# A change to a kernel

A Trainium2 kernel in raw Bass. Each change is traced through the code before it is run; then its result is given, and at the end why.

## The inputs

From the reference program:

~~~python
kernel_name = 'mk_adaln_ffn_d2_seqx_r8_e472f6'
~~~

The reference program's inputs, by name, type and shape:

~~~text
x: float32 [32, 128, 128]
cond_1024: float32 [32, 128]
L0_cond_gate_w: float32 [384, 4]
L0_cond_gate_b: float32 [4]
L0_cond_time_w: float32 [128, 8]
L0_cond_time_b: float32 [8]
L0_cond_ew1: float32 [4, 128, 512]
L0_cond_eb1: float32 [4, 512]
L0_cond_ew2: float32 [4, 512, 128]
L0_cond_eb2: float32 [4, 128]
L0_cond_sw1: float32 [128, 512]
L0_cond_sb1: float32 [512]
L0_cond_sw2: float32 [512, 128]
L0_cond_sb2: float32 [128]
L0_ffn_w_router: float32 [128, 8]
L0_ffn_w_gating: float32 [128, 8]
L0_ffn_w_gate: float32 [8, 128, 512]
L0_ffn_w_up: float32 [8, 128, 512]
L0_ffn_w_down: float32 [8, 512, 128]
L1_cond_W_router: float32 [8, 256]
L1_cond_router_bias: float32 [8]
L1_cond_s_w1: float32 [2, 256, 128]
L1_cond_s_w3: float32 [2, 256, 128]
L1_cond_s_w2: float32 [2, 128, 256]
L1_cond_r_w1: float32 [8, 128, 128]
L1_cond_r_w2: float32 [8, 128, 128]
L1_ffn_U1: float32 [128, 32]
L1_ffn_V1: float32 [32, 512]
L1_ffn_b1: float32 [512]
L1_ffn_U2: float32 [512, 32]
L1_ffn_V2: float32 [32, 128]
L1_ffn_b2: float32 [128]
~~~

## The kernel

This version passes the check below. Parts that the changes do not touch are left out, as marked.

~~~python
from contextlib import ExitStack
import concourse.bass as bass
from concourse import mybir
ALU = mybir.AluOpType
ACT = mybir.ActivationFunctionType
F32 = mybir.dt.float32
F32R = mybir.dt.float32r
AX = mybir.AxisListType.X
P = 128
NB = 32
NT = NB * P
BLK = 512
NBLK = NT // BLK
SEG = (0, 42, 86, 128)
LATE = NBLK - 3
LAG = 5
NH = LAG + 1
NS = 6
NG = 3
NZ = 4
NO = 2
WARM = 2
SM = {}
_at = 0
for _name, _n in [("gw", 12), ("tw", 8), ("wrx", 8), ("wrt", 8), ("rw", 16), ("gb", 4), ("tb", 8), ("rb", 8),
                  ("sb1", 4), ("sb2", 1), ("b1", 4), ("b2", 1), ("cond", 32), ("desc8", 8),
                  ("group", 13), ("m2", 1), ("slot", 80), ("odd", 68), ("below", 20), ("upto", 160), ("tri32", 32), ("sample", 128),
                  ("ident", 128), ("ones", 128)]:
    SM[_name] = (_at, _at + _n)
    _at += _n
SMALL = _at
SOON = SM["m2"][1]
AW = 1024
BW = 1536
UP = 2048
DN = 1536
FW = 1184
BIG = 3e38
FULL, SMALL_GROUPS, WIDE = 12, 8, 2
NGRP = FULL + SMALL_GROUPS
NPAIR = 4 * NGRP
def group_order():
    rows = [(4 * i, 4 if i < FULL else 2 if i < NGRP - WIDE else 3, i) for i in range(NGRP)]
    of = {"F": rows[:FULL], "H": rows[FULL:NGRP - WIDE], "T": rows[NGRP - WIDE:]}
    return [of[c].pop(0) for c in "HFFFHFTFFHFTFFHFFHFH"]
def group_slots():
    slots = [4 * i + j + 1 for i in range(FULL) for j in range(4)]
    for i in range(SMALL_GROUPS):
        a = 4 * FULL + 2 * i + 1
        slots += [a, a + 1, a + 4 if i >= SMALL_GROUPS - WIDE else -1, -1]
    return slots
GROUPS = group_order()
FRONT = 6
UROW = 1024 + 4
DROW = 1024 + 1 + P
NR = 3
LOW = slice(64, 96)
class Item:
    def __init__(self, kind, blk, ex, f, last):
        self.kind, self.blk, self.ex, self.f, self.last = kind, blk, ex, f, last
        self.cols = GROUPS[blk][1] * P if kind == "G" else BLK
        self.whole = kind == "F" and (f % 2 == 1 and (blk, f) != (NBLK - 1, 3) if blk >= LATE else (blk, f) in ((0, 1), (2, 1)))
        self.inplace = kind in "AG"
        self.border = ex if kind == "R" and blk % 2 == 1 and blk < NBLK - 1 else 0
        self.later = self.border == 6 or (kind, blk, ex) == ("R", NBLK - 1, 5)
class Order:
    def __init__(self, sem):
        self.sem, self.at = sem, {}
    def add(self, key):
        self.at[key] = len(self.at) + 1
    def of(self, key):
        return self.sem, self.at[key]
def plan():
    items = []
    for blk in range(FRONT):
        items += [Item("A", blk, 0, f, f == 3) for f in range(4)]
    for g in range(NGRP):
        items += [Item("G", g, 0, f, f == 3) for f in range(4)]
    for blk in range(FRONT, NBLK):
        items += [Item("A", blk, 0, f, f == 3) for f in range(4)]
    for ex in range(8):
        for blk in range(NBLK):
            items += [Item("B", blk, ex, f, f == 3) for f in range(4)]
    def shared(blk):
        return [Item("S", blk, f // 2, f % 2, False) for f in range(4)]
    def routed(blk):
        return [Item("R", blk, e, 0, e == 7) for e in range(8)]
    def final(blk):
        return [Item("F", blk, 0, f, f == 3) for f in range(4)]
    for b in range(0, NBLK, 2):
        items += shared(b) + shared(b + 1)
        for f in (b - 2, b - 1):
            if 0 <= f < LATE:
                items += final(f)
        items += routed(b) + routed(b + 1)
    for b in range(LATE, NBLK):
        items += final(b)
    return items
def bc(ap, axis, shape):
    return ap.unsqueeze(axis).to_broadcast(shape)
def build(nc, x_d, small_d, pack_d, wa_d, wb_d, wc_d, wf_d, scr_d, wup_d, wdown_d, out_d):
    with ExitStack() as ctx:
        def sb(name, shape, dt=F32, c=None):
            return (c or ctx).enter_context(nc.sbuf_tensor(name, shape, dt))
        def sem(name):
            return ctx.enter_context(nc.semaphore(name))
        XT = sb("XT", [P, NBLK, BLK])
        XHL = sb("XHL", [P, NBLK, 2, BLK], F32R)
        XH, XL = XHL[:, :, 0, :], XHL[:, :, 1, :]
        XSAMPLE = XT[:, :, :].rearrange("p b n -> p (b n)").rearrange("p (s t) -> p s t", t=P)
        sm = sb("sm", [P, SMALL])
        WBH0 = sb("WBH0", [P, BW], F32R)
        WBL0 = sb("WBL0", [P, BW], F32R)
        ST = sb("ST", [P, 2, BW])
        CWB = sb("CWB", [P, 2, 4 * BLK])
        HH = sb("HH", [P, NH, BLK], F32R)
        HL = sb("HL", [P, NH, BLK], F32R)
        TMP = sb("TMP", [P, 2, BLK])
        CB = sb("CB", [P, 2, BLK])
        LR = sb("LR", [P, NB, 16])
        TP = sb("TP", [P, NB, 8])
        Gs = sb("Gs", [P, 3, NB])
        Wseg = sb("Wseg", [P, 3, 4])
        WR = sb("WR", [P, 2, 8], F32R)
        RZ = sb("RZ", [P, 2, 224], F32R)
        small4 = sb("small4", [P, 16, 4])
        pairs = sb("pairs", [P, 2, 4, NPAIR])
        wide4 = sb("wide4", [P, 9, 4])
        WP = sb("WP", [P, NPAIR])
        index = sb("index", [P, NGRP, 9], mybir.dt.int32)
        sc = sb("sc", [P, NB])
        q0 = sb("q0", [P, 256])
        q1 = sb("q1", [P, 128])
        q2 = sb("q2", [P, 256])
        q3 = sb("q3", [P, 256])
        q4 = sb("q4", [P, 128])
        r0 = sb("r0", [P, 32])
        r1 = sb("r1", [P, 32])
        r2 = sb("r2", [P, 32])
        actx = ctx.enter_context(ExitStack())
        GX = sb("GX", [P, NR, BLK], F32, actx)
        GHL = sb("GHL", [P, 2, 2, BLK], F32R, actx)
        AC = sb("AC", [P, NB + 4, P], F32, actx)
        WAS = sb("WAS", [P, 2, 2, 512], F32R, actx)
        GWU = sb("GWU", [P, NR, UROW], F32R, actx)
        GWD = sb("GWD", [P, NR, DROW], F32R, actx)
        WM = sb("WM", [P, 2, BLK], F32, actx)
        actx.close()
        Hf = sb("Hf", [P, NS, BLK])
        FOLD = sb("FOLD", [P, 12, 32])
        WBH1 = sb("WBH1", [P, BW], F32R)
        WBL1 = sb("WBL1", [P, BW], F32R)
        WCH = sb("WCH", [P, UP], F32R)
        WCL = sb("WCL", [P, UP], F32R)
        V2S = sb("V2S", [P, P], F32R)
        V1S = sb("V1S", [P, BLK], F32R)
        Sg = sb("Sg", [P, NG, BLK])
        WD = sb("WD", [P, 12, 4, 32], F32R)
        U2S = sb("U2S", [P, 4, 4, 32], F32R)
        U2F = sb("U2F", [P, BLK])
        PH = sb("PH", [P, BLK], F32R)
        PS = sb("PS", [P, 2, BLK], F32R)
        QS = sb("QS", [P, BLK], F32R)
        ps = [ctx.enter_context(nc.psum_tensor(f"ps{i}", [P, BLK], F32)) for i in range(8)]
        WBH, WBL = [WBH0, WBH1], [WBL0, WBL1]
        zb, ob, ab = ps[0:NZ], ps[NZ:NZ + NO], ps[NZ + NO:8]
        def S(name):
            return sm[:, SM[name][0]:SM[name][1]]
        def col(name, i=0):
            a = SM[name][0] + i
            return sm[:, a:a + 1]
        f_x = [sem(f"f_x{i}") for i in range(NBLK)]
        f_sm, f_sm2, f_pack = sem("f_sm"), sem("f_sm2"), sem("f_pack")
        f_st = [sem("f_st0"), sem("f_st1")]
        f_wa = [sem(f"f_wa{i}") for i in range(5)]
        f_tile, f_tile2 = sem("f_tile"), sem("f_tile2")
        s_tile_hi, s_tile_lo = sem("s_tile_hi"), sem("s_tile_lo")
        f_scr = [[sem(f"f_scr{i}{g}") for g in range(2)] for i in range(2)]
        f_cw = [sem("f_cw0"), sem("f_cw1")]
        f_first = [sem(f"f_first{i}") for i in range(NBLK)]
        f_wex = [sem(f"f_wex{i}") for i in range(4)]
        f_gx, f_gu, f_gd = [[sem(f"{n}{i}") for i in range(NR)] for n in ("f_gx", "f_gu", "f_gd")]
        f_gate = [[sem(f"f_gate{p}{i}") for i in range(8)] for p in range(2)]
        f_u2 = sem("f_u2")
        f_out = [sem(f"f_out{i}") for i in range(NBLK)]
        s_zero = sem("s_zero")
        s_warm = sem("s_warm")
        s_z = sem("s_z")
        s_down = sem("s_down")
        s_small = sem("s_small")
        s_act = sem("s_act")
        s_prod = sem("s_prod")
        s_gated = sem("s_gated")
        s_hi_act, s_hi_dve = sem("s_hi_act"), sem("s_hi_dve")
        s_lo_dve, s_lo_pool = sem("s_lo_dve"), sem("s_lo_pool")
        s_wa_hi, s_wa_lo, s_wa0_lo = sem("s_wa_hi"), sem("s_wa_lo"), sem("s_wa0_lo")
        s_w_hi, s_w_lo, s_u2 = sem("s_w_hi"), sem("s_w_lo"), sem("s_u2")
        s_fold, s_wd = sem("s_fold"), sem("s_wd")
        s_x_hi, s_x_lo0, s_x_lo, s_x_end = sem("s_x_hi"), sem("s_x_lo0"), sem("s_x_lo"), sem("s_x_end")
        s_a_hi, s_a_lo = sem("s_a_hi"), sem("s_a_lo")
        s_g_hi, s_g_lo = sem("s_g_hi"), sem("s_g_lo")
        s_b_hi, s_b_lo = sem("s_b_hi"), sem("s_b_lo")
        s_fin, s_acc = sem("s_fin"), sem("s_acc")
        s_ab, s_ph, s_ps = sem("s_ab"), sem("s_ph"), sem("s_ps")
        s_chain, s_gp, s_ein, s_exp, s_q4, s_tanh = [sem(n) for n in ("s_chain", "s_gp", "s_ein", "s_exp", "s_q4",
                                                                      "s_tanh")]
        s_max = sem("s_max")
        s_odds, s_power, s_score = sem("s_odds"), sem("s_power"), sem("s_score")
        s_gw, s_wr = sem("s_gw"), sem("s_wr")
        s_rz, s_four = sem("s_rz"), sem("s_four")
        s_seg, s_sel, s_pairs, s_past, s_index, s_wm = [sem(n) for n in ("s_seg", "s_sel", "s_pairs", "s_past", "s_index",
                                                                         "s_wm")]
        items = plan()
        slots = len(items) + LAG + 20
        for k, it in enumerate(items):
            if it:
                it.k = k
        real = [it for it in items if it]
        for n, it in enumerate(real):
            it.n = n
        pos = {(it.kind, it.blk, it.ex, it.f): it for it in real}
        downs = {}
        for it in real:
            near = {1: 1, 2: 1, 3: 2}.get(it.f, 0) if it.kind == "G" and it.blk == NGRP - 1 else 0
            it.d = it.k + LAG - near
            downs.setdefault(it.d, []).append(it)
        def done(kind, blk, ex, f):
            return pos[kind, blk, ex, f].d
        t_g = done("G", NGRP - 1, 0, 3)
        t_a = [max(t_g, done("A", b, 0, 3)) for b in range(NBLK)]
        t_b = [done("B", b, 7, 3) for b in range(NBLK)]
        t_c = [done("R", b, 7, 0) for b in range(NBLK)]
        t_f = [done("F", b, 0, 3) for b in range(NBLK)]
        def when(times, after=0):
            return {t + after: b for b, t in enumerate(times)}
        split_a = {t_g + t: b for b, t in enumerate((4, 5, 6, 7, 9, 12, 13, 14))}
        route_a = {t_g + 5: (0,), t_g + 6: (1, 2), t_g + 7: (3,)}
        logit_a = {t + 1: v[-1] // 4 for t, v in route_a.items() if v[-1] % 4 == 3}
        lag_b = [t + (4 if b % 4 == 3 else 5) for b, t in enumerate(t_b)]
        split_b, route_b, logit_b = when(t_b, 2), when(lag_b[:4]), when(lag_b[:4], 1)
        four = {t_g + 16: "A", lag_b[7]: "B"}
        four_copy = {t + 1: v for t, v in four.items()}
        four_turn, four_logit = [{t + i + (v == "B"): v for t, v in four.items()} for i in (2, 3)]
        build_rz = {pos["G", 10, 0, 3].k: "A", pos["B", 0, 2, 0].k + 7: "B"}
        soft_a = {t_g + 8: 0, t_g + 20: 1}
        soft_at = {}
        for t, g in soft_a.items():
            for step, slot in ((0, 0), (2, 1), (3, 1), (4, 2), (5, 3), (6, 3 + g)):
                soft_at.setdefault(t + slot, []).append((g, step))
        exp_a = {t + 1: g for t, g in soft_a.items()}
        pick = [[lag_b[3] + 1 + i for i in (0, 1, 2, 3, 4, 5, 6, 7, 9, 10)],
                [pos["S", 2, 0, 0].k + i for i in (-1, 0, 1, 2, 3, 4, 5, 6, 11, 12)]]
        pick_at = {}
        for g in range(2):
            for i, t in enumerate(pick[g]):
                pick_at[t] = g, i
        soft_b = {pick[0][0]: 0}
        odds = pick[1][0] - 10
        turn_step = [6, 7]
        turn_a = {t + turn_step[g]: g for t, g in soft_a.items()}
        turned_a = {t + turn_step[g] + 1: g for t, g in soft_a.items()}
        turn_b, turned_b = {pick[g][8]: g for g in range(2)}, {pick[g][9]: g for g in range(2)}
        low_rank = when(t_c, 1)
        first_f = pos["F", 0, 0, 2].k
        read_q, last_mm, add_y = when(t_f, 1), when(t_f, 5), when(t_f, 6)
        split_wa = {1 + 2 * j: (1 + j // 2, j % 2) for j in range(8)}
        spilled = {}
        for t, (i, h) in split_wa.items():
            spilled.setdefault(t + 2, []).append((i, h))
        first_load = 19
        split_x, split_x4, high_x4 = {0: (2, 3), 17: (5,)}, 12, 9
        g_in, g_best, g_top, g_exp, g_sort, g_odd, g_count, g_key, g_past, g_table = 10, 9, 10, 12, 12, 11, 12, 14, 16, 18
        g_count2, g_key2, g_index, g_sum, g_gate, g_both, g_gates, g_weight = 13, 15, 17, 20, 21, 22, 24, 25
        split_end = {pos["G", g, 0, 2].k: s for g, s in ((2, (6, 0)), (3, (6, 1)), (7, (7, 0)), (8, (7, 1)))}
        split_g = {pos["G", g - 1, 0, {1: 1, 2: 2}.get(g, 0)].k if g else pos["G", 0, 0, 0].k - 1: g for g in range(NGRP)}
        first_b = [pos["B", 0, ex, 0].k for ex in range(8)]
        text = first_b[2]
        fill_b = {pos["G", 8, 0, 0].k: 0, first_b[0] + LAG + 10: 1}
        fill_b |= {first_b[ex - 1] + 2: ex for ex in range(2, 8)}
        split_wb = {t + 7 + k: (ex, k) for t, ex in fill_b.items() if ex for k in range(3)}
        split_wb |= {pos["G", g, 0, 2].k: (0, k) for k, g in enumerate((12, 13, 15))}
        c0 = first_b[1] + LAG + 12
        fill_c = {c0: 0, c0 + 1: 1, c0 + 4: 2, c0 + 6: 3}
        split_wc = {c0 + 2: (0, 0), c0 + 3: (0, 512), c0 + 4: (1, 0), c0 + 5: (1, 512)}
        split_v1, stack_u2, split_v2 = c0 + 9, c0 + 10, c0 + 11
        whole_u2 = split_v2 + 1
        fold, folded = c0 + 13, c0 + 14
        read = {}
        for it in real:
            if it.last and it.kind in "AGB":
                late = {("B", 0, 0): 4, ("B", 4, 0): 2}.get((it.kind, it.blk, it.ex), 0)
                read.setdefault(it.d + late, []).append(it)
        z_users = []
        for k in range(slots):
            if k < len(items) and items[k]:
                it = items[k]
                it.z = []
                for j in range(2 if it.kind in "BS" else 1):
                    it.z.append(len(z_users))
                    z_users.append((it, j))
        n_prod, n_gated = {}, {}
        hi, lo = {}, {}
        n_hi_act = n_hi_dve = n_lo_dve = n_lo_pool = 0
        for it in real:
            if it.kind in "BS":
                n_prod[it.n] = len(n_prod) + 1
            if it.kind == "R":
                n_gated[it.n] = len(n_gated) + 1
            if it.whole:
                it.hi_act = it.lo_pool = False
                lo[it.n] = s_down, it.n + 1
                continue
            end = (it.kind, it.blk, it.f) == ("F", NBLK - 1, 3)
            turn = (it.kind, it.ex, it.f) == ("S", 1, 1) and it.blk in (3, 5)
            it.hi_act = end or (it.kind in "BS" and not turn) or (it.kind in "AG" and (it.k != 0 if it.k < 20 else it.k % 4 != 0)) or (
                it.kind == "F" and it.blk < LATE and it.k % 2 == 1) or (it.kind == "R" and it.ex % 4 != 3)
            it.lo_pool = (it.kind == "B" and it.k % 4 in ((1, 3) if it.ex == 7 and it.blk > 2 else (1,))) or (
                it.kind == "F" and (end or (it.blk, it.f) == (LATE + 1, 0) if it.blk >= LATE else it.k % 2 == 1)) or (
                it.kind == "R" and it.ex % 4 != 1 and (it.blk, it.ex) != (NBLK - 1, 7)) or (it.kind == "S" and it.blk // 2 == 1 and not turn)
            if it.hi_act:
                n_hi_act += 1
                hi[it.n] = s_hi_act, n_hi_act
            else:
                n_hi_dve += 1
                hi[it.n] = s_hi_dve, n_hi_dve
            if it.lo_pool:
                n_lo_pool += 1
                lo[it.n] = s_lo_pool, n_lo_pool
            else:
                n_lo_dve += 1
                lo[it.n] = s_lo_dve, n_lo_dve
        def hidden(it):
            if it.kind in "AGF":
                return s_act, it.n + 1
            return (s_gated, n_gated[it.n]) if it.kind == "R" else (s_prod, n_prod[it.n])
        def hidden_place(it):
            return zb[it.z[0] % NZ][:, 0:it.cols] if it.inplace else Hf[:, it.n % NS, :]
        def z_free(z):
            it, j = z_users[z]
            if it.kind == "R":
                return s_gated, n_gated[it.n]
            if it.inplace:
                return lo[it.n]
            return (s_act, it.n + 1) if j == 0 else (s_prod, n_prod[it.n])
        def sg_free(it):
            n = it.n - NG
            while n >= 0:
                if real[n].kind in "BS":
                    return hidden(real[n])
                n -= NG
            return None
        units = {}
        for it in real:
            if it.kind != "F":
                key = (it.kind, it.blk, it.ex) if it.kind in "AGB" else ("C", it.blk)
                it.new = key not in units
                it.u = units.setdefault(key, len(units))
            else:
                it.new = it.f == 0
        n_units_ab = NBLK + NGRP + 8 * NBLK
        def o_free(u):
            return (s_fin, u + 1) if u < n_units_ab else (s_ps, u - n_units_ab + 1)
        t_of = {}
        for it in real:
            if it.kind in "GB" and it.last:
                t_of[it.kind, it.blk, it.ex] = len(t_of)
        def acc_done(t):
            return s_acc, sum(GROUPS[g][1] for g in range(min(t + 1, NGRP))) + max(0, t + 1 - NGRP)
        def acc_a(b):
            return acc_done(NGRP - 1) if b < FRONT else (s_fin, pos["A", b, 0, 3].u + 1)
        ab_of, ab_done = {}, Order(s_ab)
        small = Order(s_small)
        ph = Order(s_ph)
        w_hi, w_lo = Order(s_w_hi), Order(s_w_lo)
        scr_slots = {}
        for k in range(slots):
            if k == g_in:
                ab_of["gl"] = len(ab_of)
                small.add("gl")
            if k == g_sort:
                ab_of["t"] = len(ab_of)
                small.add("sort")
            if k == g_table:
                small.add("table")
            if k == g_gates:
                small.add("gates")
            if k == g_weight:
                ab_done.add("t")
            if k == text + 2:
                ab_of["text"] = len(ab_of)
                small.add("text")
            if k == text + 4:
                ab_done.add("text")
            for g in range(2):
                if k == (odds if g else pick[0][0]):
                    ab_of["pick", g] = len(ab_of)
            if k == fold:
                ab_of["fold"] = len(ab_of)
                small.add("fold")
            if k == folded:
                ab_done.add("fold")
            for layer, route, logit, turn, turned in (("A", route_a, logit_a, turn_a, turned_a),
                                                      ("B", route_b, logit_b, turn_b, turned_b)):
                if k in route and layer == "B":
                    ab_of[layer, route[k]] = len(ab_of)
                    small.add((layer, route[k]))
                if k in route and layer == "A":
                    for b in route[k]:
                        if b % 4 == 0:
                            ab_of["A", "half", b // 4] = len(ab_of)
                        small.add((layer, b))
                if k in turn:
                    ab_of[layer, "turn", turn[k]] = len(ab_of)
                    small.add((layer, "turn", turn[k]))
                if k in logit:
                    ab_done.add((layer, 4 * logit[k] + 3 if layer == "A" else logit[k]))
                if k in turned:
                    ab_done.add((layer, "turn", turned[k]))
                    scr_slots[layer, turned[k]] = k
            if k in four:
                ab_of[four[k], "four", 1] = len(ab_of)
                small.add((four[k], "four"))
            if k in four_turn:
                ab_of[four_turn[k], "logits", 1] = len(ab_of)
# ... lines 425 to 451 left out
        def ab_bank(key):
            return ab[ab_of[key] % 2]
# ... lines 454 to 466 left out
        def out_place(b):
            return CB[:, b % 2, :] if b < NBLK - 2 else Sg[:, b % 2, :]
        def q_bank(b):
            if b == NBLK - 1:
                return ob[(pos["R", b, 7, 0].u + 1) % NO]
            return ab_bank(("Q", b))
        def pick_place(g):
            v = lambda a: a.rearrange("p (t e) -> p t e", e=8)
            return [v(ab_bank(("pick", g))[:, i * 128:i * 128 + 128]) for i in range(3)]
        def ph_free(key):
            before = [k for k, v in ph.at.items() if v == ph.at[key] - 1]
            if not before:
                return None
            return (s_ps, before[0][1] + 1) if before[0][0] == "P" else ab_done.of(before[0])
        st_fills = [[], []]
# ... lines 482 to 489 left out
        def st_split(key):
            if key[0] == "B":
                return w_lo.of(("B", key[1], 2))
            return [w_lo.of(("C", 0, 512)), w_lo.of(("C", 1, 512)), small.of("fold"), w_hi.of("v2")][key[1]]
        last_a = pos["A", NBLK - 1, 0, 3].n + 1
        load_x = {pos["G", g - NR, 0, 1].k: g for g in range(NR, NGRP)}
        load_u = {pos["G", g - NR, 0, 3].k + 1: g for g in range(NR, NGRP)}
        load_d = {pos["G", g - NR, 0, 3].k + LAG + 1: g for g in range(NR, NGRP)}
        gate_slots = {}
        for b in range(NBLK):
# ... lines 500 to 504 left out
        def gate_place(b, ex):
            if b % 2:
                return ST[:, ex // 3, ex % 3 * BLK:ex % 3 * BLK + BLK] if ex < 6 else TMP[:, ex - 6, :]
            return CWB[:, ex // 4, (ex % 4) * BLK:(ex % 4) * BLK + BLK]
        stage_a = [ST[:, 0, 0:AW], ST[:, 1, 0:AW], CWB[:, 0, 0:AW], CWB[:, 0, AW:2 * AW], CWB[:, 1, 0:AW]]
        def tokens(it, part):
            return GHL[:, it.blk % 2, part, 0:it.cols] if it.kind == "G" else XHL[:, it.blk, part, :]
        def tokens_loaded(g):
            return f_gx[g % NR], 16 * sum(GROUPS[i][1] for i in range(g % NR, g + 1, NR))
        def up_weights(it, j):
            if it.kind in "AG":
                a = it.f * P
                wh, wl = expert_weights(0 if it.kind == "A" else it.blk % NR + 1, 0)
                return wh[:, a:a + P], wl[:, a:a + P]
            if it.kind == "B":
                a = j * 512 + it.f * P
                return WBH[it.ex % 2][:, a:a + P], WBL[it.ex % 2][:, a:a + P]
            a = it.ex * 512 + j * 256 + it.f * P if it.kind == "S" else 1024 + it.ex * P
            return WCH[:, a:a + P], WCL[:, a:a + P]
        def down_weights(it):
            if it.kind in "AG":
                a = it.f * P
                wh, wl = expert_weights(0 if it.kind == "A" else it.blk % NR + 1, 1)
                return wh[:, a:a + P], wl[:, a:a + P]
            a = 1024 + it.f * P
            return WBH[it.ex % 2][:, a:a + P], WBL[it.ex % 2][:, a:a + P]
        def expert_weights(i, h):
            if i == 0:
                return WAS[:, h, 0, :], WAS[:, h, 1, :]
            w = (GWD if h else GWU)[:, (i - 1) % NR, :]
            return w[:, 0:512], w[:, 512:1024]
        def biases(g):
            return GWU[:, g % NR, 1024:UROW].bitcast(F32)
        def result_bias(g):
            return GWD[:, g % NR, 1024:1025].bitcast(F32)
        def result_mask(g):
            return GWD[:, g % NR, 1025:DROW].bitcast(F32)
        def block_sums(b):
            return AC[:, 4 * b:4 * b + 4, :].rearrange("p s t -> p (s t)")
        def low_weights(it):
            i = 2 * it.ex + it.f if it.kind == "S" else 4 + it.ex
            return (WD[:, i, :, :] if it.kind in "SR" else U2S[:, it.f, :, :]).rearrange("p r c -> p (r c)")
        def sync_program(e):
# ... lines 548 to 558 left out
            for k in range(slots):
                for b, ex in gate_slots.get(k, []):
                    if b > 1:
                        e.wait_ge(s_gated, n_gated[pos["R", b - 2, ex, 0].n])
# ... lines 563 to 572 left out
                if k in turned_a:
# ... lines 574 to 579 left out
                    for b in range(4):
                        c = slice(b * BLK, b * BLK + BLK)
                        e.dma_start(CWB[:, g, c], src[c].partition_broadcast(P)).then_inc(f_first[4 * g + b], 16)
                for i, h in spilled.get(k, []):
                    d = wdown_d if h else wup_d
                    w = (GWD if h else GWU)[:, (i - 1) % NR, 0:1024]
# ... lines 586 to 613 left out
                if k in load_u:
# ... lines 615 to 617 left out
                    if g == NR:
                        load_down(e, 2, found[2])
                    if g + 1 < NGRP:
                        found.append(sources(g + 1))
                if k in load_d:
# ... lines 623 to 671 left out
        def indices(engine, g, a, b, most):
            _, v = nc.values_load_multi_w_load_instructions(
                index[0:1, GROUPS[g][2], a:b], engines=(engine,), min_val=0, max_val=most,
                skip_runtime_bounds_check_because="the table counts 32 samples and 4 experts and is clamped")
            return v
        def sources(g):
            v = indices(mybir.EngineType.SP, g, 0, 5, NB - 1)
            expert = nc.s_assert_within(v[4], 0, 3, skip_runtime_bounds_check_because="the table counts 4 experts and is clamped")
            return v[0:GROUPS[g][1]] + (expert,)
        def load_tokens(e, g, v):
            for j in range(GROUPS[g][1]):
                e.dma_start(GX[:, g % NR, j * P:j * P + P],
                            XSAMPLE[:, bass.ds(v[j], 1), :].rearrange("p s t -> p (s t)")).then_inc(f_gx[g % NR], 16)
        def load_up(e, g, v):
            e.dma_start(GWU[:, g % NR, :].bitcast(F32),
                        wup_d[bass.ds(v[-1], 1)].rearrange("x p n -> (x p) n")).then_inc(f_gu[g % NR], 16)
        def load_down(e, g, v):
            e.dma_start(GWD[:, g % NR, :].bitcast(F32),
                        wdown_d[bass.ds(v[-1], 1)].rearrange("x p n -> (x p) n")).then_inc(f_gd[g % NR], 16)
        def tensor_program(e):
# ... lines 692 to 697 left out
            for k in range(slots):
# ... lines 699 to 791 left out
                if k == g_table:
# ... lines 793 to 797 left out
                    mm.then_inc(s_small, 1)
                for it in downs.get(k, ()):
                    down(e, it)
                if k == g_sort:
# ... lines 802 to 903 left out
        def high(e, it):
            if it.hi_act:
                e.wait_ge(*hidden(it))
                if it.n >= NH:
                    e.wait_ge(s_down, it.n - NH + 1)
                e.activation(HH[:, it.n % NH, 0:it.cols], hidden_place(it), ACT.Copy).then_inc(s_hi_act, 1)
        def scalar_program(e):
# ... lines 911 to 922 left out
            for k in range(slots):
# ... lines 924 to 1017 left out
                if k == 1 or 5 <= k <= len(items) and k not in (high_x4, first_f) and items[k - 1] and not items[k - 1].later:
                    high(e, items[k - 1])
                for it in read.get(k, ()):
                    if it.kind == "A" and it.blk < FRONT:
                        e.wait_ge(s_down, it.n + 1)
                        e.activation(block_sums(it.blk), ob[it.u % NO][:, :], ACT.Identity,
                                     bias=col("sb2")).then_inc(s_fin, 1)
        def vector_program(e):
            n_chain = [0]
            def link(i):
                n_chain[0] += 1
                i.then_inc(s_chain, 1)
            def after():
                e.wait_ge(s_chain, n_chain[0])
            def gates(k):
# ... lines 1033 to 1073 left out
                if k == g_best:
# ... lines 1075 to 1085 left out
                    after()
                    e.tensor_scalar(diff, shifted, one(0), None, ALU.subtract).then_inc(s_ein, 1)
                    link(e.scalar_tensor_tensor(out=rank1, in0=shifted, scalar=one(0), in1=desc, op0=ALU.is_equal,
                                                op1=ALU.mult))
                    after()
                    link(e.tensor_reduce(one(4), rank1, AX, ALU.max))
                if k == g_top:
                    after()
                    link(e.tensor_scalar(hot, rank1, one(4), None, ALU.is_equal))
                    after()
                    link(e.scalar_tensor_tensor(out=rest, in0=hot, scalar=-BIG, in1=shifted, op0=ALU.mult, op1=ALU.add))
# ... lines 1097 to 1115 left out
                    def before(out, number):
                        wide = bc(bc(number, 1, [NB, 5, 4]), 3, shape)
                        link(e.tensor_tensor(more, wide, upto, ALU.is_gt))
                        after()
                        link(e.tensor_reduce(out, more.rearrange("p a e j -> p a (e j)"), AX, ALU.add))
                        after()
                if k == g_odd:
# ... lines 1123 to 1127 left out
                    link(e.tensor_tensor(hits, bc(count, 2, [NB, 4, 17]),
                                         S("odd")[0:NB, :].rearrange("p (e j) -> p e j", e=4), ALU.is_equal))
                    link(e.tensor_scalar(late, rank, 3.0, None, ALU.is_gt))
                    after()
                    link(e.tensor_reduce(v(33), hits, AX, ALU.add))
# ... lines 1133 to 1141 left out
                    after()
                    link(e.tensor_scalar(taken, odds, float(WIDE), None, ALU.min))
                    after()
                    link(e.scalar_tensor_tensor(out=three, in0=odds[:, 1:5], scalar=float(WIDE), in1=taken[:, 0:4],
# ... lines 1146 to 1151 left out
                if k == g_count:
                    after()
                    before(fours, rest4)
                    link(e.tensor_scalar(within, fours, float(FULL), None, ALU.min))
                    link(e.tensor_scalar(odd, rest4, 2.0, 3.0, ALU.mult, ALU.add))
                    link(e.scalar_tensor_tensor(out=is3, in0=past3, scalar=0.0, in1=sel, op0=ALU.is_le, op1=ALU.mult))
# ... lines 1158 to 1191 left out
                if k == g_sum:
# ... lines 1193 to 1202 left out
                    after()
                    link(e.tensor_scalar(prob, ex, one(2), None, ALU.mult))
                    after()
                    link(e.tensor_tensor(both, sel, prob, ALU.mult))
                if k == g_gate:
                    after()
                    link(e.tensor_reduce(one(7), both, AX, ALU.add))
                    after()
                    link(e.tensor_scalar(one(8), one(7), 1e-8, None, ALU.add))
                    after()
                    link(e.reciprocal(one(9), one(8)))
                    after()
                    link(e.tensor_scalar(wgt, both, one(9), None, ALU.mult))
                if k == g_both:
                    shape = [NB, 4, NPAIR]
# ... lines 1218 to 1221 left out
                if k == g_past:
                    past = q1[0:1, 0:4 * NGRP].rearrange("p (g e) -> p g e", e=4)
                    few = bk[0:1, 192:192 + 4 * SMALL_GROUPS].rearrange("p (g e) -> p g e", e=4)
                    shape = [1, SMALL_GROUPS, 4]
# ... lines 1226 to 1230 left out
                    after()
                    link(e.tensor_tensor(past[:, FULL:NGRP, :], past[:, FULL:NGRP, :], few, ALU.mult))
                    after()
                    link(e.tensor_reduce(bk[0:1, 232:232 + NGRP], past, AX, ALU.add))
                    after()
                    e.tensor_scalar(index[0:1, :, 4], bk[0:1, 232:232 + NGRP], 3.0, None, ALU.min).then_inc(s_past, 1)
                if k == g_index:
                    shape = [1, NGRP, 4]
                    table = bj[0:1, 264:264 + NPAIR].rearrange("p (g s) -> p g s", s=4)
                    spare = q1[0:1, 0:NPAIR].rearrange("p (g s) -> p g s", s=4)
# ... lines 1241 to 1260 left out
            def soft(g, k):
# ... lines 1262 to 1285 left out
                if k == 5:
                    after()
                    link(e.tensor_scalar(r1[:, 0:16], r0[:, 0:16], 1e-9, None, ALU.add))
                    after()
                    link(e.reciprocal(r2[:, 0:16], r1[:, 0:16]))
# ... lines 1291 to 1299 left out
            def choose(g, k):
# ... lines 1301 to 1337 left out
                if k == 5:
# ... lines 1339 to 1344 left out
                    after()
                    link(e.tensor_scalar(r1[:, 0:16], r0[:, 0:16], 1e-9, None, ALU.add))
                if k == 6:
                    after()
                    link(e.reciprocal(r2[:, 0:16], r1[:, 0:16]))
                    link(e.tensor_scalar(r0[:, 0:16], r0[:, 0:16], 1e-9, None, ALU.is_gt))
                    after()
                    link(e.tensor_scalar(r0[:, 16:32], r0[:, 0:16], -0.5, 0.5, ALU.mult, ALU.add))
# ... lines 1353 to 1365 left out
            def finish(it):
                bk = ob[it.u % NO]
                e.wait_ge(s_down, it.n + 1)
                if it.kind == "A":
                    e.wait_ge(*acc_done(NGRP - 1))
                    e.scalar_tensor_tensor(out=block_sums(it.blk), in0=bk[:, :], scalar=col("sb2"),
                                           in1=block_sums(it.blk), op0=ALU.add, op1=ALU.add).then_inc(s_fin, 1)
# ... lines 1373 to 1409 left out
            for k in range(slots):
# ... lines 1411 to 1430 left out
                if k in four_logit:
# ... lines 1432 to 1442 left out
                    e.tensor_tensor(out, got[:, :, :, 0:n], out, ALU.add).then_inc(s_ab, 1)
                for g, step in soft_at.get(k, []):
                    if (g, step) not in ((1, 5), (1, 6)):
                        soft(g, step)
# ... lines 1447 to 1462 left out
                if k == odds + 3:
                    t = pick_place(1)[0]
                    e.wait_ge(s_power, 2)
                    link(e.tensor_scalar(t, t, 1.0, None, ALU.add))
                    after()
                    link(e.reciprocal(t, t))
# ... lines 1469 to 1497 left out
                if k == folded:
                    bk = ab_bank("fold")
                    e.wait_ge(*small.of("fold"))
                    e.tensor_scalar(FOLD[:, 0:4, :], bk[:, 0:128].rearrange("p (i c) -> p i c", c=32), 0.125, None,
                                    ALU.mult).then_inc(s_fold, 1)
                    e.tensor_scalar(FOLD[:, 4:12, :], bk[:, 128:384].rearrange("p (i c) -> p i c", c=32), 0.25, None,
                                    ALU.mult).then_inc(s_ab, 1)
                if k == split_v2:
# ... lines 1506 to 1536 left out
                if k < len(items) and items[k] and items[k].kind in "BS":
# ... lines 1538 to 1542 left out
                    e.tensor_tensor(Hf[:, it.n % NS, :], zb[z % NZ][:, :], Sg[:, it.n % NG, :], ALU.mult).then_inc(
                        s_prod, 1)
                for g, step in soft_at.get(k, []):
                    if (g, step) in ((1, 5), (1, 6)):
                        soft(g, step)
# ... lines 1548 to 1573 left out
                if k in behind:
                    gates(k)
                for it in read.get(k, ()):
                    if not (it.kind == "A" and it.blk < FRONT):
                        finish(it)
        def gpsimd_program(e):
# ... lines 1580 to 1586 left out
            for k in range(slots):
# ... lines 1588 to 1597 left out
                if k == split_x4:
                    e.wait_ge(f_x[4], 16)
                    e.wait_ge(s_x_hi, 5)
                    e.tensor_tensor(XL[:, 4, :], XT[:, 4, :], XH[:, 4, :].bitcast(F32), ALU.subtract).then_inc(s_x_lo, 1)
                for b in split_x.get(k, ()):
                    e.wait_ge(f_x[b], 16)
                    if b == 5:
# ... lines 1605 to 1666 left out
                if 1 <= k <= len(items) and items[k - 1] and items[k - 1].lo_pool:
                    it = items[k - 1]
                    e.wait_ge(*hi[it.n])
                    e.tensor_tensor(HL[:, it.n % NH, :], Hf[:, it.n % NS, :], HH[:, it.n % NH, :].bitcast(F32),
                                    ALU.subtract).then_inc(s_lo_pool, 1)
                for it in read.get(k, ()):
                    if it.kind == "G":
                        t = t_of["G", it.blk, 0]
# ... lines 1675 to 1688 left out
        def _(e):
            sync_program(e)
        @block.tensor
        def _(e):
            tensor_program(e)
        @block.scalar
        def _(e):
            scalar_program(e)
        @block.vector
        def _(e):
            vector_program(e)
        @block.gpsimd
        def _(e):
            gpsimd_program(e)
def kernel(**inputs):
# ... lines 1704 to 1709 left out
    def rows(w):
        return w.reshape(-1, P, w.shape[-1]).transpose(1, 0, 2).reshape(P, -1)
    def cols(v):
        return v.reshape(-1, P).T
    def every(v):
        return np.broadcast_to(v.reshape(1, -1), (P, v.size))
    x = a["x"][:, perm, :].reshape(NT, P).T
    part = np.arange(P)[:, None] // 32
    wr = a["L1_cond_W_router"]
    small = {
# ... lines 1720 to 1726 left out
        "odd": every(np.tile(np.r_[3:33:2, 30, 30].astype(f32), 4)),
        "below": every((np.arange(4) < np.arange(5)[:, None]).astype(f32)),
        "upto": every(np.where(np.arange(4)[:, None] < np.arange(5)[:, None, None], np.arange(3, 35, 4), 999).astype(f32)),
        "slot": every(np.array(group_slots(), f32)), "tri32": np.pad(np.triu(np.ones((NB, NB), f32)), [(0, P - NB), (0, 0)]),
        "sample": np.repeat(np.arange(P, dtype=f32)[:, None] - NB, P, 1),
        "m2": -(part == 1).astype(f32),
        "ident": np.eye(P, dtype=f32), "ones": np.ones((P, P), f32),
# ... lines 1734 to 1750 left out
    u2 = rows(np.tile(a["L1_ffn_U2"], (1, 4)))
    wf = [a["L1_ffn_U1"], np.tile(a["L1_ffn_V1"], (4, 1)), u2, np.tile(a["L1_ffn_V2"], (4, 1))]
    nc = bacc.Bacc("TRN2", target_bir_lowering=False, num_devices=1)
    arrays, args = {}, []
    for name, v in [("x", x), ("small", small), ("pack", pack), ("wa", np.concatenate(wa, 1)), ("wb", wb),
# ... lines 1756 to 1758 left out
        args.append(nc.dram_tensor(f"in_{name}_dram", v.shape, mybir.dt.from_np(v.dtype), kind="ExternalInput").ap())
    args.append(nc.dram_tensor("scratch", (2, 2, P, P), F32, kind="Internal").ap())
    args.append(nc.dram_tensor("expert_up", (4, P, UROW), F32, kind="Internal").ap())
    args.append(nc.dram_tensor("expert_down", (4, P, DROW), F32, kind="Internal").ap())
    args.append(nc.dram_tensor("out_0_dram", (P, NT), F32, kind="ExternalOutput").ap())
# ... lines 1764 to 1769 left out
~~~

## The check

Each version is built for the chip and then run in the instruction-level simulator with its race detector on. The run must end, and the outputs must be finite and agree with the reference within bounds. A version can fail by a data race, a semaphore race, a deadlock, NaN or inf, wrong values, a read of memory that it has not written, or a refusal by the build. The simulator fills memory that was never written with NaN and refuses most reads of bytes that still belong to an earlier tile.

## Change 1, to the kernel above

~~~diff
--- before.py
+++ after.py
@@ -12,7 +12,7 @@
 BLK = 512
 NBLK = NT // BLK
 SEG = (0, 42, 86, 128)
-LATE = NBLK - 3
+LATE = NBLK - 2
 LAG = 5
 NH = LAG + 1
 NS = 6
~~~

### Trace

1. The diff has one hunk: `LATE = NBLK - 3` becomes `NBLK - 2`. With `NT = 4096` and `BLK = 512`, `NBLK = 8`, so LATE goes from 5 to 6. It reaches `plan()` (item order), `Item.whole`, `hi_act`, and `lo_pool` (`(it.blk, it.f) == (LATE + 1, 0)`). Through order it moves the PH and PS steps, the ab banks, and the counts on s_hi_* and s_lo_*. No shape changes.

2. Is each final emitted once? `if 0 <= f < LATE` gives F0, F1 at b=2, F2, F3 at b=4, and now F4 and F5 at b=6. `range(LATE, NBLK)` gives F6, F7. Eight finals, no duplicate, so `pos` has every key and no lookup fails.

3. Slot numbers. A: 24, G: 80, A: 8, B: 256, so the C part starts at 368. Pair 0 has 8 S and 16 R, ending at 392. Pairs 2 and 4 have 32 items each, ending at 456. The last pair before the change: S 456-463, F4 464-467, R6 468-475, R7 476-483, F5 484-487, F6 488-491, F7 492-495. After it: S 456-463, F4 464-467, F5 468-471, R6 472-479, R7 480-487, F6 488-491, F7 492-495. The total stays 496.

4. Do the counters agree for F5? It was `whole` for f = 1, 3 and now is not. Its `hi_act` and `lo_pool` now follow `it.k % 2 == 1`: 469 and 471 go to ScalarE and Pool, 468 and 470 to VectorE. `high` is issued for `items[k - 1]`, and Pool waits `hi[it.n]`. Counts are regenerated in item order, and F1 and F3 already travel by this path. This place closes. The `(LATE + 1, 0)` case moves from F6 to F7, f=0, and stays a Pool subtraction behind `hi`.

5. Is the input of a final ready when its up item comes? The routed units of a block accumulate in a "C" unit. `t_c = done("R", b, 7, 0)`, and `low_rank = when(t_c, 1)`. `o_free` says a C bank is released by `s_ps`, so the step at that slot turns the finished bank into PH and PS. A final multiplies the V1 weights by this low-rank result.
   F5: R(5,7) is at 455, its down at 460, low rank at 461, first F5 item at 468. Seven slots of distance.
   F6: R(6,7) is at 479, down 484, low rank 485, first F6 item 488. Three slots.

6. F7, before the change: R(7,7) at 483, down 488, low rank 489, F7 f=0 at 492: three slots. After: R(7,7) at 487, `it.d = it.k + LAG - near` with `near = 0` gives 492, low rank at 493, while F7 f=0 is the item of slot 492. The consumer's slot is now earlier than the producer's slot.

7. Can the engines absorb this inversion? The up matmul of item 492 needs PS of block 7, that is s_ps at 8. That increment needs the last R7 down, also slot 492 on TensorE. If ups precede `for it in downs.get(k, ())` in a slot, TensorE waits for a value that needs its own later matmul. The up lines are among those left out, so this inner order is not printed.

8. If the down comes first, the PH/PS work is still at slot 493 of its engines. The activation of F7 f=0 waits for its z, and its high copy is at `k - 1 = 492`, also slot 493; F7 f=0 has `hi_act` False, so VectorE holds it. Any ScalarE or VectorE work on item 492 placed ahead of the low-rank step closes a cycle: z needs PS, PS needs the blocked queue. The Trainium skill's PSUM page describes the ScalarE and VectorE queues as strict FIFO, so neither can step past its blocked entry. Only a layout with the down first and all PH/PS steps ahead of item 492's work would escape.

9. PS reuse: `PS` has two slots. Block 7 writes slot 1 after F5, whose last up is 471; block 6 writes slot 0 at 485 after F4's last up at 467. Neither conflicts. The Q steps for F4 and F5 repeat the spacing of F2 and F3: `t_f` four apart.

10. Weighing: the renumbering is consistent, and the reordered F5 has ample distance. F7 is the weak place: its first up at 492 stands one slot before low rank at 493, where three slots of lead existed. The wait and the inner slot order are in omitted lines, but a final must be guarded by s_ps, so a cyclic wait is the forecast, met before any wrong value could form.

Verdict before the run: it deadlocks (chance of passing: 10 in 100).

### Result

The version deadlocked.

~~~text
DeadlockException: Deadlock detected!
simulate(): machine quiescent with 15 timeline(s) still parked — deadlock:
  Core 0: DVE waits for ACT, ACT waits for PE, PE waits for DVE.
  Core 0: DVE is stuck at I-13263 (EventSemaphore, just before kernel.py:1515): s_ph (Sem207) is 13 and must be >= 14. ACT I-10106 (Activation, kernel.py:981) would add 1, but comes 3 instructions after I-10102, where ACT is stuck; 2 more instructions would add to it.
  Core 0: ACT is stuck at I-10102 (EventSemaphore, just before kernel.py:1008): s_z (Sem176) is 780 and must be >= 781. PE I-7186 (Matmult, kernel.py:817) would add 1, but PE is stuck at it; 3 more instructions would add to it.
  Core 0: PE is stuck at I-7186 (Matmult, kernel.py:817): s_ps (Sem208) is 7 and must be >= 8. DVE I-13264 (TensorScalarPtr, kernel.py:1515) would add 1, but comes 1 instruction after I-13263, where DVE is stuck.
  Core 0: SP is stuc
~~~

## Trying a fix

Steps 6 to 8 found it: PE at `s_z` 781 is F7's f = 0, needing `s_ps` 8; DVE needs `s_ph` 14 from ACT, parked on that z. The cut message adds nothing against this. F7 needs its three-slot lead back, with F4 and F5 left early.

~~~diff
--- before.py
+++ after.py
@@ -95,5 +95,5 @@
         items += routed(b) + routed(b + 1)
     for b in range(LATE, NBLK):
-        items += final(b)
+        items += final(b) + [None] * (4 if b == LATE else 0)
     return items
 def bc(ap, axis, shape):
~~~

Four empty slots move F7 to 496-499, while R(7,7)'s down stays at 492 and low rank at 493, so the old lead of three returns. F6 keeps 488-491. Printed loops test `items[k]` or `items[k - 1]` for emptiness, `slots` grows with the list, and item numbers skip the gaps. The risk is a left-out line that reads an entry without that test, or a bank order that changes where P7 now meets F6's downs. Chance of passing: 83 in 100.

The patched version passed the check.

The run confirms that a gap ahead of F7 ends the deadlock, with F4 and F5 still before R6. It does not show that all four empty slots are needed, nor was the patched version run on a chip. The patch cures the fault and gives up F7's items following F6's directly. Another place is the `near` term of `it.d`, which could bring the last R7 downs earlier.

## Why change 1 failed

The deciding rule is that a wait on an in-order queue must not stand ahead of work that its own release needs. The Trainium skill's PSUM page gives the order that it rests on: ScalarE and VectorE queues are strict FIFO, and matmuls start in program order. Before the change, F5's four items stood between R7 and F6, so block 7's low-rank step came ahead of F7. A chip would hang too.

The trace in hindsight. The forecast was right, with the right cause. Step 6 decided it, and it holds, as do steps 3 and 5. Steps 7 and 8 rested on left-out lines for the `s_ps` guard and the order inside a slot. The message settles the guard and that ACT met the `s_z` wait ahead of the `s_ph` activation. It does not settle whether downs precede ups in a slot, since the reported cycle contains no down. Step 7's version of the cycle is therefore unconfirmed. The patched version passed with the low-rank slot unchanged and F7 moved later, which agrees with step 6.

To carry over. When a change reorders items in a slot-scheduled pipeline, recompute for every block whose distance may have changed, the last one included, both the producer's slot (down plus low rank) and the consumer's first slot. A consumer placed earlier on in-order queues can close a cycle of waits.
